# A change to a kernel

A Trainium2 kernel in raw Bass for eight cores. Each change is traced through the code before it is run; then its result is given, and at the end why.

## The inputs

From the reference program:

~~~python
kernel_name = 'mk_macaron_d1_jaxref_r8_61f9f3'
~~~

The reference program's inputs, by name, type and shape, before any split over the cores:

~~~text
L0_attn_hidden_states: float32 [16, 256, 256]
L0_attn_W_in: float32 [256, 1064]
L0_attn_conv_w: float32 [544, 4]
L0_attn_conv_b: float32 [544]
L0_attn_A_log: float32 [8]
L0_attn_D_skip: float32 [8]
L0_attn_dt_bias: float32 [8]
L0_attn_norm_w: float32 [512]
L0_attn_W_out: float32 [512, 256]
L0_ffn_Wg: float32 [2, 256]
L0_ffn_W0a: float32 [512, 256]
L0_ffn_b0a: float32 [512]
L0_ffn_W0b: float32 [256, 512]
L0_ffn_b0b: float32 [256]
L0_ffn_W1a: float32 [512, 256]
L0_ffn_b1a: float32 [512]
L0_ffn_W1b: float32 [256, 512]
L0_ffn_b1b: float32 [256]
~~~

## The kernel

This version passes the check below. Parts that the changes do not touch are left out, as marked.

~~~python
from contextlib import ExitStack
import numpy as np
import concourse.bass as bass
from concourse import mybir
F32 = mybir.dt.float32
BF16 = mybir.dt.bfloat16
F32R = mybir.dt.float32r
ALU = mybir.AluOpType
ACT = mybir.ActivationFunctionType
NCORES = 8
P = 128
BATCH, SEQ, D = 16, 256, 256
NSEQ = BATCH // NCORES
TOKENS = NSEQ * SEQ
TPS = SEQ // P
NTILE = NSEQ * TPS
KD = D // P
FF = 512
NEXP = 2
HT = NEXP * FF // P
NPAIR = HT // 2
DI = 512
NQ = DI // P
NH, HD = 8, 64
NS = 16
TAPS = 4
EPS = 1e-5
TC = TPS * NH
C_ROW, DT_ROW = 32, 64
BC_ROWS = C_ROW + NS
W_BC, W_X, W_G, NWT = 0, 1, 1 + NQ, 1 + 2 * NQ
CONVS = 1 + NQ
Q_B0 = 0
Q_CW = Q_B0 + HT
Q_CB = Q_CW + CONVS * TAPS
Q_DS = Q_CB + CONVS
Q_NW = Q_DS + NQ
Q_DTB = Q_NW + NQ
Q_AL = Q_DTB + NH
Q_END = Q_AL + NH
K_ID = 0
K_TRI = K_ID + 4 * P
K_SUF = K_TRI + P
K_MASK = K_SUF + P
K_FIRST = K_MASK + P
K_END = K_FIRST + 1
A_LOW, A_HIGH = 60.0, 28.7
FAST = 200.0
SPLIT_BY_POOL = (6, 7)
MATRIX_BY_POOL = ((0, 0, 1), (0, 1, 0), (0, 1, 1), (1, 0, 1), (1, 1, 1))
Y_SPLIT_BY_DVE = ((1, 1),)
NORMED_BY_ACT = (3,)
def artanh_series(n):
    nodes = (1 + np.cos(np.pi * (2 * np.arange(n) + 1) / (2 * n))) / 18
    r = np.sqrt(nodes)
    return [float(c) for c in np.linalg.solve(np.vander(nodes, n, increasing=True), 2 * np.arctanh(r) / r)]
NBANK = 8
PSUM_FILLS = [
    [("T", 0), ("L1", 0, 1), ("L1", 0, 2), ("L2", 0, 0, 0), ("L1", 1, 3), ("BC", 0), ("DEC", 0, 0, 1), ("X", 1, 0)],
    [("L1", 0, 0), ("L1", 0, 3), ("L1", 1, 1), ("T", 2), ("DT", 0), ("L2", 1, 1, 1), ("G", 0, 0), ("SB", 1),
     ("SUM", 1), ("O", 0, 1), ("PX", 1, 0), ("HP", 1), ("O", 1, 0), ("L2", 2, 1, 1)],
    [("T", 1), ("L2", 0, 1, 1), ("L2", 1, 0, 0), ("X", 0, 1), ("PX", 0, 1), ("O", 0, 0), ("CPT", 1), ("Y", 1, 0),
     ("L1", 2, 3), ("L2", 2, 1, 0)],
    [("L2", 0, 1, 0), ("L2", 1, 1, 0), ("L2", 1, 0, 1), ("DEC", 0, 1, 1), ("DT", 1), ("X", 1, 1), ("PX", 1, 1),
     ("L1", 2, 0), ("L1", 2, 2), ("O", 1, 1), ("L2", 2, 0, 1), ("L1", 3, 3), ("L2", 3, 1, 1)],
    [("L1", 1, 0), ("L2", 0, 0, 1), ("L1", 1, 2), ("X", 0, 0), ("BC", 1), ("G", 1, 0), ("DEC", 1, 1, 1), ("L1", 2, 1),
     ("Y", 1, 1), ("MS", 1, 0), ("MS", 1, 1), ("L2", 2, 0, 0), ("L1", 3, 2), ("L2", 3, 0, 0)],
    [("SB", 0), ("G", 0, 1), ("CPT", 0), ("Y", 0, 0), ("MS", 0, 0), ("MS", 0, 1)],
    [("SUM", 0), ("DEC", 0, 1, 0), ("DEC", 1, 0, 1), ("DEC", 1, 0, 0), ("T", 4), ("L1", 3, 0), ("L2", 3, 0, 1)],
    [("T", 3), ("DEC", 0, 0, 0), ("PX", 0, 0), ("HP", 0), ("Y", 0, 1), ("G", 1, 1), ("DEC", 1, 1, 0), ("T", 5),
     ("L1", 3, 1), ("L2", 3, 1, 0)],
]
def psum_places():
    return {what: (b, before) for b, fills in enumerate(PSUM_FILLS) for before, what in enumerate(fills)}
WI_PARTS = [slice(KD * P * m, KD * P * n) for m, n in ((W_BC, W_X), (W_X, W_X + 2), (W_X + 2, W_G), (W_G, W_G + 2),
                                                       (W_G + 2, NWT))]
def macaron(nc, x, wa, wb, win, wout, params, consts, wg, bout, out):
    ctx = ExitStack()
    with ctx:
        def sb(name, cols, dt=F32):
            return ctx.enter_context(nc.sbuf_tensor(name, [P, cols], dt))
        def sem(name):
            return ctx.enter_context(nc.semaphore(name))
        X = sb("X", NTILE * D)[:, :].rearrange("p (n d) -> p n d", d=D)
        n_wa, n_wb, n_wi, n_wo = NPAIR * KD * 2 * P, HT * D, NWT * KD * P, NQ * D
        WA = [sb(f"wa_{part}", n_wa, F32R) for part in ("hi", "lo")]
        WB = [sb(f"wb_{part}", n_wb, F32R) for part in ("hi", "lo")]
        WI = [sb(f"wi_{part}", n_wi, F32R) for part in ("hi", "lo")]
        WO = [sb(f"wo_{part}", n_wo, F32R) for part in ("hi", "lo")]
        wa2 = [w[:, :].rearrange("p (m k n) -> p m k n", m=NPAIR, k=KD) for w in WA]
        wb2 = [w[:, :].rearrange("p (k n) -> p k n", k=HT) for w in WB]
        wi2 = [w[:, :].rearrange("p (m k n) -> p m k n", m=NWT, k=KD) for w in WI]
        wo2 = [w[:, :].rearrange("p (k n) -> p k n", k=NQ) for w in WO]
        prm = sb("prm", Q_END)
        cst = sb("cst", K_END)
        ident, ident4 = cst[:, K_ID:K_ID + P], cst[:, K_ID:K_ID + 4 * P]
        bo = sb("bo", NEXP * D)
        wgr = sb("wgr", NEXP * D)
        gprod = [wgr[:, D:2 * D], sb("gprod", D)[:, :]]
        ones = sb("ones", 1)
        stage_ab, stage_io = sb("stage_ab", n_wa + n_wb), sb("stage_io", n_wi + n_wo)
        st_wa, st_wb = stage_ab[:, 0:n_wa], stage_ab[:, n_wa:n_wa + n_wb]
        st_wi, st_wo = stage_io[:, 0:n_wi], stage_io[:, n_wi:n_wi + n_wo]
        def feature_major(place, at):
            return place[:, at:at + NQ * SEQ].rearrange("p (q n) -> p q n", q=NQ)
        n_f = NQ * SEQ
        xs = [feature_major(stage_ab, s * n_f) for s in range(NSEQ)]
        gs = [feature_major(stage_ab, (NSEQ + s) * n_f) for s in range(NSEQ)]
        xd = [feature_major(stage_io, s * n_f) for s in range(NSEQ)]
# ... lines 110 to 112 left out
        NORMS = 3 * NSEQ
# ... lines 114 to 118 left out
        NFF = 2 * NSEQ
# ... lines 120 to 139 left out
        M = [sb(f"M{c}", NH * P) for c in range(TPS)]
# ... lines 141 to 147 left out
        bank = [ctx.enter_context(nc.psum_tensor(f"bank{n}", [P, 512], F32)) for n in range(NBANK)]
# ... lines 149 to 151 left out
        fills_done = [0] * NBANK
        def fill(pe, *what):
            b, before = place[what]
            assert fills_done[b] == before
            fills_done[b] += 1
            if before:
                pe.wait_ge(free[b], before)
            return bank[b], full[b]
        def filling(*what):
            b, _ = place[what]
            return bank[b], full[b]
        def filled(eng, *what):
            b, before = place[what]
            eng.wait_ge(full[b], before + 1)
            return bank[b], free[b]
        def emptied(eng, *what):
            b, before = place[what]
            eng.wait_ge(free[b], before + 1)
        s_x = [sem(f"x_in{n}") for n in range(NTILE)]
        s_wa = [sem(f"wa_in{p}") for p in range(NPAIR)]
        s_wb = [sem(f"wb_in{e}") for e in range(NEXP)]
        s_wi, s_wo, s_prm, s_id, s_cst, s_bo, s_wg, s_out = (sem(n) for n in (
            "wi_in", "wo_in", "params_in", "identity_in", "consts_in", "biases_in", "gate_in", "stored"))
        wa_split, wi_split, wo_split = ([sem(f"{w}_{part}_done") for part in ("hi", "lo")] for w in ("wa", "wi", "wo"))
        wb_hi_done, wb_lo_done = sem("wb_hi_done"), [sem(f"wb_lo{e}_done") for e in range(NEXP)]
        ones_set, bias_set, gate_set, wo_scaled = (sem(n) for n in ("ones_set", "bias_set", "gate_set", "wo_scaled"))
        ln = {e: sem(f"norm_{e}") for e in ("bn", "mv", "veps", "rstd", "shift0", "shift", "xn", "xn_act", "xhi")}
        ff = {e: sem(f"ffn_{e}") for e in ("dot", "masks", "hhi", "hlo", "hlo_pool", "xb0", "xb1", "xb")}
        dt = {e: sem(f"dt_{e}") for e in ("rows", "av", "clip0", "clip1", "eA", "e", "step", "dA")}
        mx = {e: sem(f"mix_{e}") for e in (
            "acc", "tap", "bc", "silu", "xd", "bwcp", "m", "m_pool", "yg", "sq", "yhi", "ssq0", "ylo", "ylo_dve", "ssq", "yr")}
        def product(pe, dst, lhs, rhs, ks, low_rhs=None, begin=True, end=True):
            passes = [(k, a, b) for k in ks for a, b in ((0, 0), (0, 1), (1, 0))]
            if low_rhs:
                passes.sort(key=lambda kab: kab[2])
            for n, (k, a, b) in enumerate(passes):
                if low_rhs and b and not passes[n - 1][2]:
                    low_rhs()
                ins = pe.matmul(dst, lhs(a, k), rhs(b, k), start=begin and n == 0,
                                stop=end and n == len(passes) - 1)
            return ins
        def pool_start(g):
            g.memset(warm, 1.0).then_inc(ones_set, 1)
            g.memset(ones[:, :], 1.0).then_inc(ones_set, 1)
            g.memset(mhalf[:, :], -0.5).then_inc(ones_set, 1)
            g.memset(cpt[:, :], 0.0).then_inc(ones_set, 1)
        def pe_warm(pe, n):
            if n == 0:
                pe.wait_ge(ones_set, 1)
            pe.matmul(bank[NBANK - 1][:, 0:SEQ], warm[:, 0:P], warm, start=True, stop=True)
        def act_warm(a):
            a.wait_ge(ones_set, 2)
            a.activation(ssq[0][:, 0:1], ones[:, :], ACT.Gelu)
        def act_wa_hi(a, p):
            a.wait_ge(s_wa[p], 16)
            cols = slice(p * n_wa // NPAIR, (p + 1) * n_wa // NPAIR)
            a.activation(WA[0][:, cols], st_wa[:, cols], ACT.Copy).then_inc(wa_split[0], 1)
        def dve_wa_lo(v, p):
            v.wait_ge(wa_split[0], p + 1)
            cols = slice(p * n_wa // NPAIR, (p + 1) * n_wa // NPAIR)
            v.tensor_tensor(WA[1][:, cols], st_wa[:, cols], WA[0][:, cols].bitcast(F32),
                            ALU.subtract).then_inc(wa_split[1], 1)
        def act_wb_hi(a, n):
            a.wait_ge(s_wb[n // 2], 16)
            cols = slice(n * n_wb // 4, (n + 1) * n_wb // 4)
            a.activation(WB[0][:, cols], st_wb[:, cols], ACT.Copy).then_inc(wb_hi_done, 1)
        def wb_lo(eng, n):
            eng.wait_ge(wb_hi_done, n + 1)
            cols = slice(n * n_wb // 4, (n + 1) * n_wb // 4)
            eng.tensor_tensor(WB[1][:, cols], st_wb[:, cols], WB[0][:, cols].bitcast(F32),
                              ALU.subtract).then_inc(wb_lo_done[n // 2], 1)
        def act_wi_hi(a, n):
            a.wait_ge(s_wi, 16)
            cols = WI_PARTS[n]
            a.activation(WI[0][:, cols], st_wi[:, cols], ACT.Copy).then_inc(wi_split[0], 1)
        def pool_wi_lo(g, n):
            g.wait_ge(wi_split[0], n + 1)
            cols = WI_PARTS[n]
            g.tensor_tensor(WI[1][:, cols], st_wi[:, cols], WI[0][:, cols].bitcast(F32),
                            ALU.subtract).then_inc(wi_split[1], 1)
        def pool_wo_scale(g):
            g.wait_ge(s_prm, 16)
            g.wait_ge(s_wo, 16)
            w = st_wo.rearrange("p (q d) -> p q d", q=NQ)
            g.tensor_tensor(w, w, prm[:, Q_NW:Q_NW + NQ].unsqueeze(2).broadcast_to([P, NQ, D]), ALU.mult).then_inc(wo_scaled, 1)
        def act_wo_hi(a):
            a.wait_ge(wo_scaled, 1)
            for n in range(2):
                cols = slice(n * n_wo // 2, (n + 1) * n_wo // 2)
                ins = a.activation(WO[0][:, cols], st_wo[:, cols], ACT.Copy)
            ins.then_inc(wo_split[0], 1)
        def pool_wo_lo(g):
            g.wait_ge(wo_split[0], 1)
            g.tensor_tensor(WO[1][:, :], st_wo, WO[0][:, :].bitcast(F32), ALU.subtract).then_inc(wo_split[1], 1)
        def pool_gate(g):
            g.wait_ge(s_wg, 16)
            g.tensor_tensor(wgr[:, 0:D], wgr[:, 0:D], wgr[:, D:2 * D], ALU.subtract).then_inc(gate_set, 1)
        def pool_bias_rows(g):
            g.wait_ge(s_bo, 16)
            g.tensor_tensor(bo[:, 0:D], bo[:, 0:D], bo[:, D:2 * D], ALU.subtract).then_inc(bias_set, 1)
            g.wait_ge(bias_set, 1)
            g.tensor_scalar(bo[:, D:2 * D], bo[:, D:2 * D], 0.5, None, ALU.mult).then_inc(bias_set, 1)
        def dve_stats(v, n, t):
            layer, s = divmod(n, NSEQ)
            if layer == 0:
                v.wait_ge(s_x[s * TPS + t], 16)
            elif layer == 1:
                combined(v, s, t)
            else:
                emptied(v, "O", s, t)
            v.bn_stats(st6[:, n, t, :], X[:, s * TPS + t, :]).then_inc(ln["bn"], 1)
        def dve_moments(v, n):
            v.wait_ge(ln["bn"], (n + 1) * TPS)
            for t in range(TPS):
                ins = v.bn_aggr(mv[:, n, t, :], st6[:, n, t, :])
            ins.then_inc(ln["mv"], 1)
        def dve_veps(v, n):
            v.wait_ge(ln["mv"], n + 1)
            v.tensor_scalar(veps[:, n, :], mv[:, n, :, 1], EPS, None, ALU.add).then_inc(ln["veps"], 1)
        def pool_rstd(g, n):
            if n == 0:
                g.wait_ge(ones_set, 3)
            g.wait_ge(ln["veps"], n + 1)
            g.tensor_tensor(rstd[:, n, :], veps[:, n, :], mhalf[:, :], ALU.pow).then_inc(ln["rstd"], 1)
        def pool_shift(g, n):
            g.wait_ge(ln["rstd"], n + 1)
            g.tensor_tensor(veps[:, n, :], mv[:, n, :, 0], rstd[:, n, :], ALU.mult).then_inc(ln["shift0"], 1)
            g.wait_ge(ln["shift0"], len([m for m in NORMED_BY_ACT if m <= n]))
            g.tensor_scalar(veps[:, n, :], veps[:, n, :], -1.0, None, ALU.mult).then_inc(ln["shift"], 1)
        def act_normed(a, n):
            s = n % NSEQ
            a.wait_ge(ln["shift"], len([m for m in NORMED_BY_ACT if m <= n]))
            for t in range(TPS):
                a.activation(xn[s][:, t, :], X[:, s * TPS + t, :], ACT.Identity, bias=veps[:, n, t:t + 1],
                             scale=rstd[:, n, t:t + 1]).then_inc(ln["xn_act"], 1)
        def normed_there(eng, n, t):
            by_act = len([m for m in NORMED_BY_ACT if m <= n])
            if n in NORMED_BY_ACT:
                eng.wait_ge(ln["xn_act"], (by_act - 1) * TPS + t + 1)
            else:
                eng.wait_ge(ln["xn"], (n - by_act) * TPS + t + 1)
        def dve_normed(v, n):
            s = n % NSEQ
            v.wait_ge(ln["rstd"], n + 1)
            for t in range(TPS):
                v.tensor_scalar(xn[s][:, t, :], X[:, s * TPS + t, :], mv[:, n, t, 0:1], rstd[:, n, t:t + 1],
                                ALU.subtract, ALU.mult).then_inc(ln["xn"], 1)
        def pe_turn(pe, n):
            s = n % NSEQ
            dst, done = fill(pe, "T", n)
            if n == 0:
                pe.wait_ge(s_id, 16)
            for t in range(TPS):
                normed_there(pe, n, t)
                for k in range(KD):
                    ins = pe.transpose(dst[:, k * SEQ + t * P:k * SEQ + (t + 1) * P], xn[s][:, t, k * P:(k + 1) * P],
                                       ident)
            ins.then_inc(done, 1)
        def act_xt_hi(a, n):
            src, _ = filled(a, "T", n)
            a.activation(xt[n % NSEQ][0].rearrange("p k n -> p (k n)"), src[:, :], ACT.Copy).then_inc(ln["xhi"], 1)
        def dve_xt_lo(v, n):
            v.wait_ge(ln["xhi"], n + 1)
            src, done = filled(v, "T", n)
            v.tensor_tensor(xt[n % NSEQ][1].rearrange("p k n -> p (k n)"), src[:, :],
                            xt[n % NSEQ][0].rearrange("p k n -> p (k n)").bitcast(F32),
                            ALU.subtract).then_inc(done, 1)
        def pe_by_xt(pe, n, dst, lhs):
            return product(pe, dst, lhs, lambda a, k: xt[n % NSEQ][a][:, k, :], range(KD),
                           low_rhs=lambda: emptied(pe, "T", n))
        def dve_gate(v, j):
            f, s = divmod(j, NSEQ)
            if j == 0:
                v.wait_ge(gate_set, 1)
            else:
                v.wait_ge(ff["dot"], j)
            normed_there(v, 2 * f * NSEQ + s, TPS - 1)
            for t in range(TPS):
                ins = v.scalar_tensor_tensor(out=gprod[t], in0=xn[s][:, t, :], scalar=1.0, in1=wgr[:, 0:D],
                                             op0=ALU.mult, op1=ALU.mult, accum_out=gdot[:, j, t:t + 1])
            ins.then_inc(ff["dot"], 1)
        def dve_masks(v, j):
            v.wait_ge(ff["dot"], j + 1)
            v.tensor_scalar(m0h[:, j, :], gdot[:, j, :], 0.0, 0.5, ALU.is_ge, ALU.mult)
            v.tensor_scalar(m1h[:, j, :], gdot[:, j, :], 0.0, 0.5, ALU.is_lt, ALU.mult).then_inc(ff["masks"], 1)
        def pe_first(pe, j, p):
            f, s = divmod(j, NSEQ)
            dst, done = fill(pe, "L1", j, p)
            norm = 2 * f * NSEQ + s
            pe.wait_ge(ln["xhi"], norm + 1)
            if j < NSEQ:
                pe.wait_ge(wa_split[1], p + 1)
            for m in range(2):
                ins = pe_by_xt(pe, norm, dst[:, m * SEQ:(m + 1) * SEQ], lambda a, k: wa2[a][:, p, k, m * P:(m + 1) * P])
            ins.then_inc(done, 1)
        def act_hidden(a, j, p):
            n = j * NPAIR + p
            src, done = filled(a, "L1", j, p)
            if j == 0:
                a.wait_ge(s_prm, 16)
            if n >= 2:
                hidden_split(a, n - 2)
            func = ACT.Gelu if p < NPAIR // NEXP else ACT.Relu
            for m in range(2):
                ins = a.activation(hidf[n % 2][:, m, :], src[:, m * SEQ:(m + 1) * SEQ], func,
                                   bias=prm[:, Q_B0 + 2 * p + m:Q_B0 + 2 * p + m + 1])
            ins.then_inc(done, 1)
        def act_hidden_hi(a, j, p):
            n = j * NPAIR + p
            emptied(a, "L1", j, p)
            a.activation(hid[j % NSEQ][0][:, 2 * p:2 * p + 2, :], hidf[n % 2], ACT.Copy).then_inc(ff["hhi"], 1)
        def hidden_lo(eng, j, p):
            n = j * NPAIR + p
            eng.wait_ge(ff["hhi"], n + 1)
            done = ff["hlo_pool"] if n in SPLIT_BY_POOL else ff["hlo"]
            eng.tensor_tensor(hid[j % NSEQ][1][:, 2 * p:2 * p + 2, :], hidf[n % 2],
                              hid[j % NSEQ][0][:, 2 * p:2 * p + 2, :].bitcast(F32), ALU.subtract).then_inc(done, 1)
        def hidden_split(eng, n):
            by_pool = len([m for m in SPLIT_BY_POOL if m <= n])
            if n in SPLIT_BY_POOL:
                eng.wait_ge(ff["hlo_pool"], by_pool)
            else:
                eng.wait_ge(ff["hlo"], n + 1 - by_pool)
        def pe_second(pe, j, t, p):
            s = j % NSEQ
            e, at = divmod(p, NPAIR // NEXP)
            if at == 0:
                dst, done = fill(pe, "L2", j, t, e)
            else:
                dst, done = filling("L2", j, t, e)
            if j < NSEQ:
                pe.wait_ge(wb_lo_done[e], 2)
            hidden_split(pe, j * NPAIR + p)
            ins = product(pe, dst[:, 0:D], lambda a, k: hid[s][a][:, k, t * P:(t + 1) * P],
                          lambda a, k: wb2[a][:, k, :], range(2 * p, 2 * p + 2), begin=(at == 0),
                          end=(at == NPAIR // NEXP - 1))
            if at == NPAIR // NEXP - 1:
                ins.then_inc(done, 1)
        def pool_bias(g, j):
            g.wait_ge(bias_set, 2)
            if j:
                for t in range(TPS):
                    combined(g, j - 1, t)
            for t in range(TPS):
                if j < NSEQ:
                    g.wait_ge(s_x[j * TPS + t], 16)
                else:
                    emptied(g, "O", j - NSEQ, t)
            g.tensor_tensor(xb[:, :, :], X[:, (j % NSEQ) * TPS:(j % NSEQ + 1) * TPS, :],
                            bo[:, D:2 * D].unsqueeze(1).broadcast_to([P, TPS, D]), ALU.add).then_inc(ff["xb1"], 1)
        def pool_bias_chosen(g, j):
            g.wait_ge(bias_set, 2)
            g.wait_ge(ff["masks"], j + 1)
            if j:
                g.wait_ge(ff["xb"], j)
            g.tensor_tensor(bsel[:, :, :], bo[:, 0:D].unsqueeze(1).broadcast_to([P, TPS, D]),
                            m0h[:, j, :].unsqueeze(2).broadcast_to([P, TPS, D]), ALU.mult).then_inc(ff["xb0"], 1)
        def pool_bias_sum(g, j):
            g.wait_ge(ff["xb0"], j + 1)
            g.wait_ge(ff["xb1"], j + 1)
            g.tensor_tensor(xb[:, :, :], xb[:, :, :], bsel[:, :, :], ALU.add).then_inc(ff["xb"], 1)
# ... lines 413 to 419 left out
        def dve_add(v, j, t):
            src, done = filled(v, "L2", j, t, 1)
            emptied(v, "L2", j, t, 0)
            v.scalar_tensor_tensor(out=X[:, (j % NSEQ) * TPS + t, :], in0=src[:, 0:D], scalar=m1h[:, j, t:t + 1],
                                   in1=part[:, t, :], op0=ALU.mult, op1=ALU.add).then_inc(done, 1)
        def combined(eng, j, t):
            emptied(eng, "L2", j, t, NEXP - 1)
        def pe_project(pe, s, dst, tile):
            pe.wait_ge(ln["xhi"], NSEQ + s + 1)
            return pe_by_xt(pe, NSEQ + s, dst, lambda a, k: wi2[a][:, tile, k, :])
        def pe_bcdt(pe, s):
            dst, done = fill(pe, "BC", s)
            pe.wait_ge(wi_split[1], 1)
            pe_project(pe, s, dst[:, 0:SEQ], W_BC).then_inc(done, 1)
        def pe_pair(pe, s, what, pair):
            dst, done = fill(pe, what, s, pair)
            first = (W_X if what == "X" else W_G) + 2 * pair
            pe.wait_ge(wi_split[1], 2 + pair + (2 if what == "G" else 0))
            for m in range(2):
                ins = pe_project(pe, s, dst[:, m * SEQ:(m + 1) * SEQ], first + m)
            ins.then_inc(done, 1)
        def conv_source(n, src):
            if n == 0:
                return slice(0, BC_ROWS), src[0:BC_ROWS, 0:SEQ]
            m = (n - 1) % 2
            return slice(0, P), src[:, m * SEQ:(m + 1) * SEQ]
        def conv_slot(s, n):
            return ("BC", s) if n == 0 else ("X", s, (n - 1) // 2)
        def act_conv(a, s, n):
            src, _ = filled(a, *conv_slot(s, n))
            r, rows = conv_source(n, src)
            w = Q_CW + n * TAPS + TAPS - 1
            a.activation(acc[s][r, n, :], rows, ACT.Identity, bias=prm[r, Q_CB + n:Q_CB + n + 1],
                         scale=prm[r, w:w + 1]).then_inc(mx["acc"], 1)
        def dve_tap(v, s, n, back):
            per_bank = 2 * (TAPS - 1) - 1
# ... lines 456 to 467 left out
        def act_silu_bc(a, s):
            emptied(a, "BC", s)
            if s:
                filled(a, "SB", s - 1)
            a.activation(bt[0:NS, :], acc[s][0:NS, 0, :], ACT.Silu)
            a.activation(ct[0:NS, :], acc[s][C_ROW:C_ROW + NS, 0, :], ACT.Silu).then_inc(mx["bc"], 1)
        def act_silu_x(a, s, pair):
            emptied(a, "X", s, pair)
            a.activation(xs[s][:, 2 * pair:2 * pair + 2, :], acc[s][:, 2 * pair + 1:2 * pair + 3, :],
                         ACT.Silu).then_inc(mx["silu"], 1)
        def act_gate(a, s, pair):
            src, done = filled(a, "G", s, pair)
            a.activation(gs[s][:, 2 * pair:2 * pair + 2, :].rearrange("p q n -> p (q n)"), src[:, :],
                         ACT.Silu).then_inc(done, 1)
        def pool_skip(g, s):
            g.wait_ge(mx["silu"], 2 * s + 2)
            g.tensor_tensor(xd[s][:, :, :], xs[s][:, :, :],
                            prm[:, Q_DS:Q_DS + NQ].unsqueeze(2).broadcast_to([P, NQ, SEQ]), ALU.mult).then_inc(mx["xd"], 1)
        def row(s):
            v, a, u, q = (dtv[s][:, n * TC:(n + 1) * TC] for n in range(4))
            dA, dtt, upto, after = (dec[s][:, k, :, :].rearrange("p c h -> p (c h)") for k in range(4))
            return v, a, u, q, dA, dtt, upto, after
        def by_head(ap):
            return ap.rearrange("p (n h) -> p n h", h=NH)
        def per_head(ap):
            return ap.unsqueeze(1).broadcast_to([P, TPS, NH])
        def act_dt_rows(a, s):
            src, _ = filled(a, "BC", s)
            a.activation(dt_rows[0:NH, :], src[DT_ROW:DT_ROW + NH, 0:SEQ], ACT.Copy).then_inc(dt["rows"], 1)
        def pe_dt(pe, s):
            dst, done = fill(pe, "DT", s)
            pe.wait_ge(dt["rows"], s + 1)
            for c in range(TPS):
                ins = pe.transpose(dst[:, c * NH:(c + 1) * NH], dt_rows[0:NH, c * P:(c + 1) * P], ident[0:NH, 0:NH])
            ins.then_inc(done, 1)
        def dve_dt_raw(v, s):
            r = row(s)[0]
            src, done = filled(v, "DT", s)
            v.tensor_tensor(by_head(r), by_head(src[:, 0:TC]), per_head(prm[:, Q_DTB:Q_DTB + NH]),
                            ALU.add).then_inc(done, 1)
        def dve_dt_abs(v, s):
            r, a = row(s)[0:2]
            emptied(v, "DT", s)
            v.scalar_tensor_tensor(out=a, in0=r, scalar=-1.0, in1=r, op0=ALU.mult, op1=ALU.max).then_inc(dt["av"], 1)
        def dve_clip(v):
            v.wait_ge(s_prm, 16)
            v.tensor_scalar(eA[:, 0:NH], prm[:, Q_AL:Q_AL + NH], A_LOW, None, ALU.min)
            v.tensor_scalar(eA[:, NH:2 * NH], prm[:, Q_AL:Q_AL + NH], A_LOW, 0.0, ALU.subtract,
                            ALU.max).then_inc(dt["clip0"], 1)
            v.wait_ge(dt["clip0"], 1)
            v.tensor_scalar(eA[:, NH:2 * NH], eA[:, NH:2 * NH], A_HIGH, None, ALU.min).then_inc(dt["clip1"], 1)
        def act_clip(a):
            a.wait_ge(dt["clip1"], 1)
            a.activation(eA[:, 2 * NH:4 * NH], eA[:, 0:2 * NH], ACT.Exp).then_inc(dt["eA"], 1)
        def act_e(a, s):
            _, av, _, _, _, _, e, _ = row(s)
            a.wait_ge(dt["av"], s + 1)
            a.activation(e, av, ACT.Exp, scale=-1.0).then_inc(dt["e"], 1)
        SERIES = artanh_series(5)
        DT_STEPS = 8 + len(SERIES)
# ... lines 528 to 559 left out
        def dt_done(eng, s):
            eng.wait_ge(dt["step"], (s + 1) * DT_STEPS)
        def act_dA(a, s):
            av, dA = row(s)[1], row(s)[4]
            dt_done(a, s)
            a.wait_ge(s_cst, 16)
            a.activation(dA, av, ACT.Exp, bias=cst[:, K_FIRST:K_FIRST + 1], scale=-1.0).then_inc(dt["dA"], 1)
        def pe_sums(pe, s):
            a = row(s)[1]
# ... lines 569 to 571 left out
            pe.matmul(dst[:, 0:TC], cst[:, K_TRI:K_TRI + P], a, start=True, stop=True)
            pe.matmul(dst[:, TC:2 * TC], cst[:, K_SUF:K_SUF + P], a, start=True, stop=True).then_inc(done, 1)
        def act_decays(a, s):
            src, done = filled(a, "SUM", s)
            a.activation(dec[s][:, 2:4, :, :].rearrange("p k c h -> p (k c h)"), src[:, 0:2 * TC], ACT.Exp,
                         scale=-1.0).then_inc(done, 1)
        def pe_bc(pe, s):
            dst, done = fill(pe, "SB", s)
            pe.wait_ge(mx["bc"], s + 1)
            for c in range(TPS):
                here = slice(c * P, (c + 1) * P)
                pe.matmul(dst[:, here], bt[0:NS, here], ct[0:NS, here], start=True, stop=True)
            for c, src in enumerate((bt, ct)):
                ins = pe.transpose(dst[:, SEQ + c * NS:SEQ + (c + 1) * NS], src[0:NS, c * P:(c + 1) * P],
                                   ident[0:NS, 0:NS])
            ins.then_inc(done, 1)
        def act_bc(a, s):
            src, done = filled(a, "SB", s)
            a.activation(sbct[s][:, :], src[:, 0:SEQ + TPS * NS], ACT.Copy).then_inc(done, 1)
        def pe_decay(pe, s, c, half):
            dst, done = fill(pe, "DEC", s, c, half)
            pe.wait_ge(dt["dA"], s + 1)
            for h in range(4):
                ins = pe.transpose(dst[:, h * P:(h + 1) * P],
                                   dec[s][:, 0, c, 4 * half + h:4 * half + h + 1].broadcast_to([P, P]), ident)
            ins.then_inc(done, 1)
        def dve_scan(v, s, c, half):
            src, done = filled(v, "DEC", s, c, half)
            if s:
                matrix_there(v, s - 1, c, half)
            v.tensor_tensor_scan(decay[c][half][:, :], src[:, :], ident4, 0.0, ALU.mult, ALU.add).then_inc(done, 1)
        def matrix_there(eng, s, c, half):
            before = [(s2, c2, h) for s2 in range(NSEQ) for c2 in range(TPS) for h in range(2) if (s2, c2, h) <= (s, c, half)]
            by_pool = len([m for m in before if m in MATRIX_BY_POOL])
            if (s, c, half) in MATRIX_BY_POOL:
                eng.wait_ge(mx["m_pool"], by_pool)
            else:
                eng.wait_ge(mx["m"], len(before) - by_pool)
        def matrix(eng, s, c, half):
            emptied(eng, "SB", s)
            emptied(eng, "DEC", s, c, half)
            if s:
                filled(eng, "Y", s - 1, c)
            eng.tensor_tensor(M[c][:, half * 4 * P:(half + 1) * 4 * P].rearrange("p (h t) -> p h t", h=4),
                              decay[c][half][:, :].rearrange("p (h t) -> p h t", h=4),
                              sbct[s][:, c * P:(c + 1) * P].unsqueeze(1).broadcast_to([P, 4, P]),
                              ALU.mult).then_inc(mx["m_pool" if (s, c, half) in MATRIX_BY_POOL else "m"], 1)
        def pe_px(pe, s, c):
            dst, done = fill(pe, "PX", s, c)
            pe.wait_ge(mx["silu"], 2 * s + 2)
            for q in range(NQ):
                ins = pe.transpose(dst[:, q * P:(q + 1) * P], xs[s][:, q, c * P:(c + 1) * P], ident)
            ins.then_inc(done, 1)
        def dve_xdt(v, s, c):
# ... lines 626 to 628 left out
            v.tensor_tensor(xdt[c][:, :].rearrange("p (h d) -> p h d", h=NH),
                            src[:, :].rearrange("p (h d) -> p h d", h=NH),
                            dec[s][:, 1, c, :].unsqueeze(2).broadcast_to([P, NH, HD]), ALU.mult).then_inc(done, 1)
        def pool_scaled_bc(g, s):
            emptied(g, "SB", s)
# ... lines 634 to 642 left out
        def by_pair(q):
            return slice(q * P // NQ, (q + 1) * P // NQ)
        def pe_state(pe, s):
            dst, done = fill(pe, "HP", s)
            pe.wait_ge(mx["bwcp"], s + 1)
            emptied(pe, "PX", s, 0)
            for q in range(NQ):
                ins = pe.matmul(dst[by_pair(q), 0:P], bw[:, by_pair(q)], xdt[0][:, q * P:(q + 1) * P], start=True, stop=True)
            ins.then_inc(done, 1)
        def dve_state(v, s):
            src, done = filled(v, "HP", s)
            if s:
                filled(v, "Y", s - 1, 1)
            v.tensor_tensor(hst[:, :], src[:, 0:P], cst[:, K_MASK:K_MASK + P], ALU.mult).then_inc(done, 1)
        def pe_cpt(pe, s):
            dst, done = fill(pe, "CPT", s)
            pe.wait_ge(mx["bwcp"], s + 1)
            pe.transpose(dst[:, 0:P], cp[:, :], ident).then_inc(done, 1)
        def act_cpt(a, s):
            src, done = filled(a, "CPT", s)
            if s:
                filled(a, "Y", s - 1, 1)
            if s == 0:
                a.wait_ge(ones_set, 4)
            for q in range(NQ):
                ins = a.activation(cpt[by_pair(q), q * P:(q + 1) * P], src[by_pair(q), 0:P], ACT.Copy)
            ins.then_inc(done, 1)
        def pe_y(pe, s, c):
            dst, done = fill(pe, "Y", s, c)
            emptied(pe, "PX", s, c)
            for half in range(2):
                matrix_there(pe, s, c, half)
            if c:
                emptied(pe, "HP", s)
                emptied(pe, "CPT", s)
            if c:
                pe.matmul(dst[:, :], hst[:, :], cpt[:, :], start=True, stop=False, skip_group_check=True)
            for q in range(NQ):
                cols = slice(q * P, (q + 1) * P)
                for h in range(2):
                    ins = pe.matmul(dst[h * HD:(h + 1) * HD, cols], xdt[c][:, (2 * q + h) * HD:(2 * q + h + 1) * HD],
                                    M[c][:, (2 * q + h) * P:(2 * q + h + 1) * P], start=(c == 0), stop=True,
                                    skip_group_check=True)
            ins.then_inc(done, 1)
        def dve_skip(v, s, c):
# ... lines 688 to 693 left out
        def dve_gated(v, s, c):
            y4 = yg[c][:, :].rearrange("p (q t) -> p q t", q=NQ)
            emptied(v, "G", s, 0)
            emptied(v, "G", s, 1)
            emptied(v, "Y", s, c)
            v.tensor_tensor(y4, y4, gs[s][:, :, c * P:(c + 1) * P], ALU.mult).then_inc(mx["yg"], 1)
        def act_y_hi(a, s, c):
            a.wait_ge(mx["yg"], s * TPS + c + 1)
            a.activation(y2[c][0][:, :], yg[c][:, :], ACT.Copy).then_inc(mx["yhi"], 1)
        def act_square(a, s, c):
            a.wait_ge(mx["yg"], s * TPS + c + 1)
            if s == 0:
                a.wait_ge(wo_split[1], 1)
            a.activation(sq[c], yg[c][:, :], ACT.Square).then_inc(mx["sq"], 1)
        def y_lo(eng, s, c):
            eng.wait_ge(mx["yhi"], s * TPS + c + 1)
            eng.tensor_tensor(y2[c][1][:, :], yg[c][:, :], y2[c][0][:, :].bitcast(F32),
                              ALU.subtract).then_inc(mx["ylo_dve" if (s, c) in Y_SPLIT_BY_DVE else "ylo"], 1)
        def y_split(eng, s, c):
            by_dve = len([m for m in Y_SPLIT_BY_DVE if m <= (s, c)])
            if (s, c) in Y_SPLIT_BY_DVE:
                eng.wait_ge(mx["ylo_dve"], by_dve)
            else:
                eng.wait_ge(mx["ylo"], s * TPS + c + 1 - by_dve)
        def pool_squares(g, s, c):
            n = s * TPS + c
            g.wait_ge(mx["sq"], n + 1)
            g.tensor_tensor(sq[c][:, 0:2 * P], sq[c][:, 0:2 * P], sq[c][:, 2 * P:4 * P], ALU.add).then_inc(mx["ssq0"], 1)
            g.wait_ge(mx["ssq0"], n + 1)
            g.tensor_tensor(ssq[c][:, :], sq[c][:, 0:P], sq[c][:, P:2 * P], ALU.add).then_inc(mx["ssq"], 1)
        def pe_ms(pe, s, c):
            dst, done = fill(pe, "MS", s, c)
            pe.wait_ge(ones_set, 3)
            pe.wait_ge(mx["ssq"], s * TPS + c + 1)
            pe.matmul(dst[:, 0:1], ssq[c][:, :], ones[:, :], start=True, stop=True).then_inc(done, 1)
        def pe_out(pe, s, c):
            dst, done = fill(pe, "O", s, c)
            pe.wait_ge(wo_split[1], 1)
            y_split(pe, s, c)
            product(pe, dst[:, 0:D], lambda a, k: y2[c][a][:, k * P:(k + 1) * P], lambda a, k: wo2[a][:, k, :],
                    range(NQ)).then_inc(done, 1)
        def dve_mean_square(v, s, c):
            n = s * TPS + c
            src, done = filled(v, "MS", s, c)
            v.tensor_scalar(yv[:, n:n + 1], src[:, 0:1], 1.0 / DI, EPS, ALU.mult, ALU.add).then_inc(done, 1)
        def pool_rms(g, s, c):
            n = s * TPS + c
            emptied(g, "MS", s, c)
            g.tensor_tensor(yr[:, n:n + 1], yv[:, n:n + 1], mhalf[:, 0:1], ALU.pow).then_inc(mx["yr"], 1)
        def dve_final(v, s, c):
            n = s * TPS + c
            src, done = filled(v, "O", s, c)
            v.wait_ge(mx["yr"], n + 1)
            v.scalar_tensor_tensor(out=X[:, n, :], in0=src[:, 0:D], scalar=yr[:, n:n + 1], in1=X[:, n, :],
                                   op0=ALU.mult, op1=ALU.add).then_inc(done, 1)
        block = ctx.enter_context(nc.Block())
        @block.sync
        def _(sp):
            xv = x.rearrange("(n p) d -> n p d", p=P)
            ov = out.rearrange("(n p) d -> n p d", p=P)
            pair = n_wa // NPAIR
            for t in range(TPS):
                sp.dma_start(X[:, t, :], xv[t]).then_inc(s_x[t], 16)
            sp.dma_start(st_wa[:, 0:pair], wa[:, 0:pair]).then_inc(s_wa[0], 16)
            sp.dma_start(cst[:, 0:P], consts[:, 0:P]).then_inc(s_id, 16)
            sp.dma_start(st_wa[:, pair:2 * pair], wa[:, pair:2 * pair]).then_inc(s_wa[1], 16)
            sp.dma_start(prm[:, :], params).then_inc(s_prm, 16)
            for n in range(TPS, NTILE):
                sp.dma_start(X[:, n, :], xv[n]).then_inc(s_x[n], 16)
            for p in range(2, NPAIR):
                sp.dma_start(st_wa[:, p * pair:(p + 1) * pair], wa[:, p * pair:(p + 1) * pair]).then_inc(s_wa[p], 16)
            sp.dma_start(wgr[:, :], wg).then_inc(s_wg, 16)
            for e in range(NEXP):
                half = slice(e * n_wb // NEXP, (e + 1) * n_wb // NEXP)
                sp.dma_start(st_wb[:, half], wb[:, half]).then_inc(s_wb[e], 16)
            sp.dma_start(bo[:, :], bout).then_inc(s_bo, 16)
            sp.dma_start(st_wi, win).then_inc(s_wi, 16)
            sp.dma_start(cst[:, P:K_END], consts[:, P:K_END]).then_inc(s_cst, 16)
            sp.dma_start(st_wo, wout).then_inc(s_wo, 16)
            for n in range(NTILE):
                combined(sp, NSEQ + n // TPS, n % TPS)
                sp.dma_start(ov[n], X[:, n, :]).then_inc(s_out, 16)
            sp.wait_ge(s_out, 16 * NTILE)
        @block.tensor
        def _(pe):
            for n in range(19):
                pe_warm(pe, n)
            pe_turn(pe, 0)
            for n in range(19, 23):
                pe_warm(pe, n)
            pe_first(pe, 0, 0)
            pe_first(pe, 0, 1)
            pe_first(pe, 0, 3)
            pe_turn(pe, 1)
            pe_first(pe, 0, 2)
            pe_second(pe, 0, 1, 0)
            pe_first(pe, 1, 0)
            pe_second(pe, 0, 1, 1)
            pe_second(pe, 0, 0, 0)
            pe_second(pe, 0, 0, 1)
# ... lines 794 to 871 left out
            pe_second(pe, 3, 0, 0)
            pe_second(pe, 3, 1, 1)
            pe_second(pe, 3, 1, 2)
            pe_second(pe, 3, 0, 2)
            pe_second(pe, 3, 0, 1)
            pe_second(pe, 3, 0, 3)
            pe_second(pe, 3, 1, 3)
        @block.scalar
        def _(a):
            act_warm(a)
            act_wa_hi(a, 0)
            act_wa_hi(a, 1)
            act_xt_hi(a, 0)
            act_wa_hi(a, 2)
            act_wa_hi(a, 3)
            act_hidden(a, 0, 0)
            act_hidden_hi(a, 0, 0)
            act_wb_hi(a, 0)
            act_hidden(a, 0, 1)
            act_wb_hi(a, 1)
            act_hidden_hi(a, 0, 1)
            act_xt_hi(a, 1)
            act_wb_hi(a, 2)
            act_hidden(a, 0, 2)
# ... lines 896 to 965 left out
            act_hidden_hi(a, 2, 3)
            act_xt_hi(a, 5)
            act_hidden(a, 3, 0)
            act_hidden_hi(a, 3, 0)
# ... lines 970 to 973 left out
            act_hidden(a, 3, 3)
            act_hidden_hi(a, 3, 3)
        @block.vector
        def _(v):
            dve_stats(v, 0, 0)
            dve_stats(v, 0, 1)
            dve_moments(v, 0)
            dve_veps(v, 0)
            dve_normed(v, 0)
            dve_wa_lo(v, 0)
            dve_stats(v, 1, 0)
            dve_xt_lo(v, 0)
            dve_wa_lo(v, 1)
            dve_wa_lo(v, 2)
            dve_stats(v, 1, 1)
            dve_wa_lo(v, 3)
            dve_moments(v, 1)
            dve_veps(v, 1)
            dve_gate(v, 0)
            dve_masks(v, 0)
            dve_normed(v, 1)
# ... lines 995 to 997 left out
            hidden_lo(v, 0, 1)
            dve_xt_lo(v, 1)
            hidden_lo(v, 0, 2)
            dve_clip(v)
# ... lines 1002 to 1135 left out
            dve_normed(v, 5)
            dve_xt_lo(v, 5)
            dve_gate(v, 3)
            dve_half(v, 2, 1)
# ... lines 1140 to 1146 left out
            dve_half(v, 3, 1)
            hidden_lo(v, 3, 3)
            dve_half(v, 3, 0)
            dve_add(v, 3, 0)
            dve_add(v, 3, 1)
        @block.gpsimd
        def _(g):
            pool_start(g)
            pool_rstd(g, 0)
            pool_gate(g)
            pool_rstd(g, 1)
            pool_bias_rows(g)
            pool_bias(g, 0)
            pool_bias_chosen(g, 0)
            wb_lo(g, 2)
            wb_lo(g, 3)
            pool_bias_sum(g, 0)
            pool_wo_scale(g)
            pool_wi_lo(g, 0)
            pool_wi_lo(g, 1)
            pool_rstd(g, 2)
            pool_bias(g, 1)
            pool_bias_chosen(g, 1)
            pool_bias_sum(g, 1)
            hidden_lo(g, 1, 2)
            hidden_lo(g, 1, 3)
            pool_wi_lo(g, 2)
            pool_wi_lo(g, 3)
            pool_rstd(g, 3)
            pool_shift(g, 3)
            pool_wi_lo(g, 4)
            pool_scaled_bc(g, 0)
            matrix(g, 0, 0, 1)
            matrix(g, 0, 1, 0)
            pool_skip(g, 0)
            matrix(g, 0, 1, 1)
            pool_wo_lo(g)
            pool_squares(g, 0, 0)
            y_lo(g, 0, 0)
            pool_squares(g, 0, 1)
            y_lo(g, 0, 1)
            pool_rms(g, 0, 0)
            pool_rms(g, 0, 1)
            pool_scaled_bc(g, 1)
            matrix(g, 1, 0, 1)
            pool_rstd(g, 4)
            pool_skip(g, 1)
            pool_bias(g, 2)
            matrix(g, 1, 1, 1)
            y_lo(g, 1, 0)
            pool_squares(g, 1, 0)
            pool_squares(g, 1, 1)
            pool_rms(g, 1, 0)
            pool_bias_chosen(g, 2)
            pool_rms(g, 1, 1)
            pool_rstd(g, 5)
            pool_bias_sum(g, 2)
            pool_bias_chosen(g, 3)
            pool_bias(g, 3)
            pool_bias_sum(g, 3)
def kernel(**inputs):
# ... lines 1208 to 1211 left out
    def tiles(w, k):
        return w.reshape(k, P, -1).transpose(1, 0, 2)
    def flat(w):
        return np.ascontiguousarray(w.reshape(P, -1))
    def rows(v):
        return np.broadcast_to(v.reshape(1, -1), (P, v.size))
    def by_column_tile(w, width):
        return tiles(w, KD).reshape(P, KD, -1, width).transpose(0, 2, 1, 3)
    wa = flat(by_column_tile(np.concatenate([a["ffn_W0a"], a["ffn_W1a"]]).T, 2 * P))
# ... lines 1221 to 1225 left out
    first[:, DT_ROW:DT_ROW + NH] = w[:, 2 * DI + 2 * NS:]
    win = flat(by_column_tile(np.concatenate([first, w[:, DI:2 * DI], w[:, 0:DI]], axis=1), P))
    wout = flat(tiles(a["attn_W_out"], NQ))
    prm = np.zeros((P, Q_END), f)
    prm[:, Q_B0:Q_B0 + HT] = np.concatenate([a["ffn_b0a"], a["ffn_b1a"]]).reshape(HT, P).T
    cw, cb = a["attn_conv_w"], a["attn_conv_b"]
    for n in range(CONVS):
        for at, lo, hi in ([(0, DI, DI + NS), (C_ROW, DI + NS, DI + 2 * NS)] if n == 0 else
                           [(0, (n - 1) * P, n * P)]):
            prm[at:at + hi - lo, Q_CW + n * TAPS:Q_CW + (n + 1) * TAPS] = cw[lo:hi]
            prm[at:at + hi - lo, Q_CB + n] = cb[lo:hi]
    prm[:, Q_DS:Q_DS + NQ] = np.repeat(a["attn_D_skip"], HD).reshape(NQ, P).T
    prm[:, Q_NW:Q_NW + NQ] = a["attn_norm_w"].reshape(NQ, P).T
    prm[:, Q_DTB:Q_DTB + NH] = rows(a["attn_dt_bias"])
    prm[:, Q_AL:Q_AL + NH] = rows(a["attn_A_log"])
    bout = np.ascontiguousarray(np.concatenate([rows(a["ffn_b0b"]), rows(a["ffn_b1b"])], axis=1))
    wg = np.ascontiguousarray(rows(a["ffn_Wg"]))
    cst = np.zeros((P, K_END), f)
    cst[:, K_ID:K_ID + 4 * P] = np.tile(np.eye(P, dtype=f), (1, 4))
    cst[:, K_TRI:K_TRI + P] = np.triu(np.ones((P, P), f))
    cst[:, K_SUF:K_SUF + P] = np.tril(np.ones((P, P), f), -1)
    cst[:, K_MASK:K_MASK + P] = np.tile(np.kron(np.eye(NH // NQ, dtype=f), np.ones((NS, HD), f)), (NQ, 1))
    cst[0, K_FIRST] = -FAST
    x = a["attn_hidden_states"].reshape(NCORES, TOKENS, D)
    shared = {"wa": wa, "wb": wb, "win": win, "wout": wout, "prm": prm, "cst": cst, "wg": wg, "bout": bout}
    nc = bacc.Bacc("TRN2", target_bir_lowering=False, num_devices=NCORES)
    args = [nc.dram_tensor("in_x", (TOKENS, D), F32, kind="ExternalInput").ap()]
    args += [nc.dram_tensor(f"in_{n}", v.shape, F32, kind="ExternalInput").ap() for n, v in shared.items()]
    out = nc.dram_tensor("out_0", (TOKENS, D), F32, kind="ExternalOutput").ap()
    macaron(nc, *args, out)
    each = [dict({f"in_{n}": v for n, v in shared.items()}, in_x=np.ascontiguousarray(x[c])) for c in range(NCORES)]
    r = run_bass_kernel_spmd(nc, each, core_ids=list(range(NCORES)))
    return np.concatenate([r.results[c]["out_0"] for c in range(NCORES)]).reshape(BATCH, SEQ, D)
~~~

## The check

Each version is built for the chip and then run in the instruction-level simulator with its race detector on. The run must end, and the outputs must be finite and agree with the reference within bounds. A version can fail by a data race, a semaphore race, a deadlock, NaN or inf, wrong values, a read of memory that it has not written, or a refusal by the build. The simulator fills memory that was never written with NaN and refuses most reads of bytes that still belong to an earlier tile.

## Change 1, to the kernel above

~~~diff
--- before.py
+++ after.py
@@ -39,7 +39,7 @@
 Q_AL = Q_DTB + NH
 Q_END = Q_AL + NH
 K_ID = 0
-K_TRI = K_ID + 4 * P
+K_TRI = K_ID + P
 K_SUF = K_TRI + P
 K_MASK = K_SUF + P
 K_FIRST = K_MASK + P
@@ -65,7 +65,7 @@
      ("L1", 2, 0), ("L1", 2, 2), ("O", 1, 1), ("L2", 2, 0, 1), ("L1", 3, 3), ("L2", 3, 1, 1)],
     [("L1", 1, 0), ("L2", 0, 0, 1), ("L1", 1, 2), ("X", 0, 0), ("BC", 1), ("G", 1, 0), ("DEC", 1, 1, 1), ("L1", 2, 1),
      ("Y", 1, 1), ("MS", 1, 0), ("MS", 1, 1), ("L2", 2, 0, 0), ("L1", 3, 2), ("L2", 3, 0, 0)],
-    [("SB", 0), ("G", 0, 1), ("CPT", 0), ("Y", 0, 0), ("MS", 0, 0), ("MS", 0, 1)],
+    [("WG",), ("SB", 0), ("G", 0, 1), ("CPT", 0), ("Y", 0, 0), ("MS", 0, 0), ("MS", 0, 1)],
     [("SUM", 0), ("DEC", 0, 1, 0), ("DEC", 1, 0, 1), ("DEC", 1, 0, 0), ("T", 4), ("L1", 3, 0), ("L2", 3, 0, 1)],
     [("T", 3), ("DEC", 0, 0, 0), ("PX", 0, 0), ("HP", 0), ("Y", 0, 1), ("G", 1, 1), ("DEC", 1, 1, 0), ("T", 5),
      ("L1", 3, 1), ("L2", 3, 1, 0)],
@@ -93,11 +93,12 @@
         wo2 = [w[:, :].rearrange("p (k n) -> p k n", k=NQ) for w in WO]
         prm = sb("prm", Q_END)
         cst = sb("cst", K_END)
-        ident, ident4 = cst[:, K_ID:K_ID + P], cst[:, K_ID:K_ID + 4 * P]
+        ident = cst[:, K_ID:K_ID + P]
+        ident4 = sb("ident4", 4 * P)[:, :]
         bo = sb("bo", NEXP * D)
-        wgr = sb("wgr", NEXP * D)
-        gprod = [wgr[:, D:2 * D], sb("gprod", D)[:, :]]
-        ones = sb("ones", 1)
+        wg_row, wgr = sb("gprod", NEXP * D), sb("wgr", D)
+        gprod = [wg_row[:, t * D:(t + 1) * D] for t in range(TPS)]
+        ones, ones_row = sb("ones", 1), sb("ones_row", P)
         stage_ab, stage_io = sb("stage_ab", n_wa + n_wb), sb("stage_io", n_wi + n_wo)
         st_wa, st_wb = stage_ab[:, 0:n_wa], stage_ab[:, n_wa:n_wa + n_wb]
         st_wi, st_wo = stage_io[:, 0:n_wi], stage_io[:, n_wi:n_wi + n_wo]
@@ -174,7 +175,8 @@
             "wi_in", "wo_in", "params_in", "identity_in", "consts_in", "biases_in", "gate_in", "stored"))
         wa_split, wi_split, wo_split = ([sem(f"{w}_{part}_done") for part in ("hi", "lo")] for w in ("wa", "wi", "wo"))
         wb_hi_done, wb_lo_done = sem("wb_hi_done"), [sem(f"wb_lo{e}_done") for e in range(NEXP)]
-        ones_set, bias_set, gate_set, wo_scaled = (sem(n) for n in ("ones_set", "bias_set", "gate_set", "wo_scaled"))
+        ones_set, bias_set, gate_row_set, ident4_set, wo_scaled = (sem(n) for n in (
+            "ones_set", "bias_set", "gate_row_set", "ident4_set", "wo_scaled"))
         ln = {e: sem(f"norm_{e}") for e in ("bn", "mv", "veps", "rstd", "shift0", "shift", "xn", "xn_act", "xhi")}
         ff = {e: sem(f"ffn_{e}") for e in ("dot", "masks", "hhi", "hlo", "hlo_pool", "xb0", "xb1", "xb")}
         dt = {e: sem(f"dt_{e}") for e in ("rows", "av", "clip0", "clip1", "eA", "e", "step", "dA")}
@@ -194,11 +196,16 @@
             g.memset(warm, 1.0).then_inc(ones_set, 1)
             g.memset(ones[:, :], 1.0).then_inc(ones_set, 1)
             g.memset(mhalf[:, :], -0.5).then_inc(ones_set, 1)
+            g.memset(ones_row[0:1, :], 1.0).then_inc(ones_set, 1)
             g.memset(cpt[:, :], 0.0).then_inc(ones_set, 1)
         def pe_warm(pe, n):
             if n == 0:
                 pe.wait_ge(ones_set, 1)
             pe.matmul(bank[NBANK - 1][:, 0:SEQ], warm[:, 0:P], warm, start=True, stop=True)
+        def act_first_loads(a):
+            a.dma_start(cst[:, 0:P], consts[:, 0:P]).then_inc(s_id, 16)
+            a.dma_start(st_wa[:, 0:n_wa // NPAIR], wa[:, 0:n_wa // NPAIR]).then_inc(s_wa[0], 16)
+            a.dma_start(prm[:, :], params).then_inc(s_prm, 16)
         def act_warm(a):
             a.wait_ge(ones_set, 2)
             a.activation(ssq[0][:, 0:1], ones[:, :], ACT.Gelu)
@@ -243,9 +250,17 @@
         def pool_wo_lo(g):
             g.wait_ge(wo_split[0], 1)
             g.tensor_tensor(WO[1][:, :], st_wo, WO[0][:, :].bitcast(F32), ALU.subtract).then_inc(wo_split[1], 1)
-        def pool_gate(g):
-            g.wait_ge(s_wg, 16)
-            g.tensor_tensor(wgr[:, 0:D], wgr[:, 0:D], wgr[:, D:2 * D], ALU.subtract).then_inc(gate_set, 1)
+        def dve_gate_row(v):
+            v.wait_ge(s_wg, 16)
+            v.tensor_tensor(wg_row[0:1, 0:D], wg_row[0:1, 0:D], wg_row[0:1, D:2 * D], ALU.subtract).then_inc(gate_row_set, 1)
+        def pe_gate_rows(pe):
+            dst, done = fill(pe, "WG")
+            pe.wait_ge(ones_set, 4)
+            pe.wait_ge(gate_row_set, 1)
+            pe.matmul(dst[:, 0:D], ones_row[0:1, :], wg_row[0:1, 0:D], start=True, stop=True).then_inc(done, 1)
+        def act_gate_rows(a):
+            src, done = filled(a, "WG")
+            a.activation(wgr[:, :], src[:, 0:D], ACT.Copy).then_inc(done, 1)
         def pool_bias_rows(g):
             g.wait_ge(s_bo, 16)
             g.tensor_tensor(bo[:, 0:D], bo[:, 0:D], bo[:, D:2 * D], ALU.subtract).then_inc(bias_set, 1)
@@ -322,7 +337,7 @@
         def dve_gate(v, j):
             f, s = divmod(j, NSEQ)
             if j == 0:
-                v.wait_ge(gate_set, 1)
+                emptied(v, "WG")
             else:
                 v.wait_ge(ff["dot"], j)
             normed_there(v, 2 * f * NSEQ + s, TPS - 1)
@@ -663,7 +678,7 @@
             if s:
                 filled(a, "Y", s - 1, 1)
             if s == 0:
-                a.wait_ge(ones_set, 4)
+                a.wait_ge(ones_set, 5)
             for q in range(NQ):
                 ins = a.activation(cpt[by_pair(q), q * P:(q + 1) * P], src[by_pair(q), 0:P], ACT.Copy)
             ins.then_inc(done, 1)
@@ -754,15 +769,12 @@
             pair = n_wa // NPAIR
             for t in range(TPS):
                 sp.dma_start(X[:, t, :], xv[t]).then_inc(s_x[t], 16)
-            sp.dma_start(st_wa[:, 0:pair], wa[:, 0:pair]).then_inc(s_wa[0], 16)
-            sp.dma_start(cst[:, 0:P], consts[:, 0:P]).then_inc(s_id, 16)
+            sp.dma_start(wg_row[0:1, :], wg).then_inc(s_wg, 16)
             sp.dma_start(st_wa[:, pair:2 * pair], wa[:, pair:2 * pair]).then_inc(s_wa[1], 16)
-            sp.dma_start(prm[:, :], params).then_inc(s_prm, 16)
             for n in range(TPS, NTILE):
                 sp.dma_start(X[:, n, :], xv[n]).then_inc(s_x[n], 16)
             for p in range(2, NPAIR):
                 sp.dma_start(st_wa[:, p * pair:(p + 1) * pair], wa[:, p * pair:(p + 1) * pair]).then_inc(s_wa[p], 16)
-            sp.dma_start(wgr[:, :], wg).then_inc(s_wg, 16)
             for e in range(NEXP):
                 half = slice(e * n_wb // NEXP, (e + 1) * n_wb // NEXP)
                 sp.dma_start(st_wb[:, half], wb[:, half]).then_inc(s_wb[e], 16)
@@ -776,11 +788,12 @@
             sp.wait_ge(s_out, 16 * NTILE)
         @block.tensor
         def _(pe):
-            for n in range(19):
+            for n in range(34):
                 pe_warm(pe, n)
             pe_turn(pe, 0)
-            for n in range(19, 23):
+            for n in range(34, 40):
                 pe_warm(pe, n)
+            pe_gate_rows(pe)
             pe_first(pe, 0, 0)
             pe_first(pe, 0, 1)
             pe_first(pe, 0, 3)
@@ -878,11 +891,13 @@
             pe_second(pe, 3, 1, 3)
         @block.scalar
         def _(a):
+            act_first_loads(a)
             act_warm(a)
             act_wa_hi(a, 0)
+            act_xt_hi(a, 0)
             act_wa_hi(a, 1)
-            act_xt_hi(a, 0)
             act_wa_hi(a, 2)
+            act_gate_rows(a)
             act_wa_hi(a, 3)
             act_hidden(a, 0, 0)
             act_hidden_hi(a, 0, 0)
@@ -980,9 +995,10 @@
             dve_moments(v, 0)
             dve_veps(v, 0)
             dve_normed(v, 0)
+            dve_gate_row(v)
             dve_wa_lo(v, 0)
+            dve_xt_lo(v, 0)
             dve_stats(v, 1, 0)
-            dve_xt_lo(v, 0)
             dve_wa_lo(v, 1)
             dve_wa_lo(v, 2)
             dve_stats(v, 1, 1)
@@ -1153,7 +1169,6 @@
         def _(g):
             pool_start(g)
             pool_rstd(g, 0)
-            pool_gate(g)
             pool_rstd(g, 1)
             pool_bias_rows(g)
             pool_bias(g, 0)
@@ -1239,9 +1254,9 @@
     prm[:, Q_DTB:Q_DTB + NH] = rows(a["attn_dt_bias"])
     prm[:, Q_AL:Q_AL + NH] = rows(a["attn_A_log"])
     bout = np.ascontiguousarray(np.concatenate([rows(a["ffn_b0b"]), rows(a["ffn_b1b"])], axis=1))
-    wg = np.ascontiguousarray(rows(a["ffn_Wg"]))
+    wg = a["ffn_Wg"].reshape(1, -1)
     cst = np.zeros((P, K_END), f)
-    cst[:, K_ID:K_ID + 4 * P] = np.tile(np.eye(P, dtype=f), (1, 4))
+    cst[:, K_ID:K_ID + P] = np.eye(P, dtype=f)
     cst[:, K_TRI:K_TRI + P] = np.triu(np.ones((P, P), f))
     cst[:, K_SUF:K_SUF + P] = np.tril(np.ones((P, P), f), -1)
     cst[:, K_MASK:K_MASK + P] = np.tile(np.kron(np.eye(NH // NQ, dtype=f), np.ones((NS, HD), f)), (NQ, 1))
~~~

### Trace

1. The diff in order.
   - `K_TRI` moves from column 512 to 128, so `K_END` becomes 513.
   - `PSUM_FILLS[5]` gains `("WG",)` at index 0.
   - `ident4` becomes its own SBUF tensor of 512 columns.
   - `wg_row` (512 columns, named "gprod") and `wgr` (256) are separate, and `gprod` views `wg_row`.
   - `ones_row` is new.
   - Semaphore `gate_set` goes; `gate_row_set` and `ident4_set` come.
   - `pool_start` gains a fourth memset, `ones_row`; `cpt` becomes the fifth.
   - `act_first_loads` takes three DMAs from sync.
   - `pool_gate` is replaced by `dve_gate_row`, `pe_gate_rows` and `act_gate_rows`.
   - `dve_gate` waits on `emptied(v, "WG")`, and `act_cpt` waits for 5.
   - Sync loads one row of `wg`. PE warms go 19/23 to 34/40.
   - ACT and DVE orders shift, and Pool loses `pool_gate`.
   - On the host, `wg` is (1, 512) and `cst` holds one identity.

2. Constants layout. K_ID=0, K_TRI=128, K_SUF=256, K_MASK=384, K_FIRST=512, K_END=513. The sync DMA `cst[:, P:K_END]` covers 128..512 and ACT's `cst[:, 0:P]` covers 0..127. Host and chip use the same names, so TRI, SUF and MASK arrive where they are read. `ident` reads 0..127, guarded by `s_id`. This closes.

3. Bank 5. `psum_places` gives WG before=0, SB 0 before=1, and G(0,1) before=2. PE calls `pe_gate_rows` ahead of any other bank 5 fill, so `fills_done[5] == 0` holds. `full[5]` becomes 1, ACT waits for 1 and its copy raises `free[5]` to 1. `pe_bc(0)` then waits `free[5] >= 1`. The later fills shift by one consistently, because every wait is computed from `place`. The warm matmuls write bank 7, and `PSUM_FILLS[7]` begins with T 3, a later PE instruction. No conflict appears here.

4. Is the gate row legal and written? DMA writes `wg_row[0:1, 0:512]` from a (1, 512) DRAM tensor. DVE waits `s_wg >= 16` and subtracts columns 256..511 from 0..255 in place on partition 0; both inputs start in quadrant 0. PE waits `ones_set >= 4` and `gate_row_set >= 1`, then multiplies F32 [1,128] by F32 [1,256] into 256 columns of one bank. Output partition p is 1.0 times the row. The Trainium skill (PSUM page) allows up to 512 fp32 columns per matmul and allows a ScalarE read. ACT writes all 128 partitions of `wgr`. This closes.

5. Does `dve_gate(0)` overwrite `gprod[0]`, which is `wg_row[:, 0:D]`, while PE still reads it? `emptied(v, "WG")` waits `free[5] >= 1`. That follows ACT's copy, which follows the matmul's completion. The same wait covers the new read of `wgr`. For j>=1, `ff["dot"] >= j` orders writes to `gprod` after the previous call. Closed by `emptied(v, "WG")`.

6. Semaphore counts. Pool's five memsets increment `ones_set` in order: warm 1, ones 2, mhalf 3, ones_row 4, cpt 5. Waits are 1 (PE warm), 2 (ACT warm), 3 (`pool_rstd`, `pe_ms`), 4 (`pe_gate_rows`) and 5 (`act_cpt`). Each covers its buffer. `s_id`, `s_wa[0]` and `s_prm` each keep one DMA of 16; the issuer changed to ACT, which can issue DMAs. The sync copies are deleted, so no double increment exists.

7. Can the new orders deadlock? ACT: loads, warm, wa_hi 0, xt_hi 0, wa_hi 1, wa_hi 2, gate_rows, wa_hi 3. xt_hi 0 needs T 0, which needs `dve_normed(0)` and `s_id`; DVE runs that before any wait on ACT. DVE then runs gate_row (DMA only), wa_lo 0 (needs wa_hi 0), xt_lo 0 (needs xt_hi 0), and wa_lo 1 and 2. `act_gate_rows` needs PE, which needs `gate_row_set`, T 0 and memsets, all upstream. wa_lo 3 needs wa_hi 3, which follows gate_rows. From other engines, `dve_gate(0)` waits directly only for gate_rows. `pe_first(0,0)` follows `pe_gate_rows` and waits for wa_lo 0 and the hi copy. No cycle.

8. ACT and DVE on T 0: `dve_xt_lo` waits `ln["xhi"] >= 1` before reading bank 0, and `pe_first(0,0)` waits the same. In `product`, `emptied(pe, "T", 0)` guards the low half. The reordering keeps every one of these waits.

9. Who writes `ident4`? Before, it was `cst[:, K_ID:K_ID + 4 * P]`, filled by the two `consts` DMAs. Now it is `ident4 = sb("ident4", 4 * P)[:, :]`, with separate bytes. Searching the added lines: no DMA, memset, copy or activation has `ident4` as output. `ident4_set` is created in the semaphore tuple but no added line increments it or waits on it.

10. Could a left-out line be the writer? The left-out lines belong to the earlier version, where `ident4` named a view of `cst` and `ident4_set` did not exist. The diff shows every changed line, and no insertion writes it. The DMA of `consts` fills `cst` alone. Pool's start writes warm, ones, mhalf, ones_row and cpt. No aliasing can be formed from `sb`, which allocates a distinct tensor.

11. Is it read? `dve_scan(v, s, c, half)` runs `v.tensor_tensor_scan(decay[c][half][:, :], src[:, :], ident4, 0.0, ALU.mult, ALU.add)`. Its waits are `full` of the DEC bank and, for s=1, `matrix_there`. `matrix(g, 0, 0, 1)` in the printed Pool list waits `emptied(eng, "DEC", 0, 0, 1)`, whose increment comes from this scan, so the scan is executed. All 512 columns on 128 partitions of `ident4` are unwritten at that read, for (0,0,1) and each of the eight scans. The simulator's fill leaves the operand's bytes NaN, and nothing replaces them before the scan reads them.

12. Space. `cst` drops 384 columns, `ident4` adds 512, `ones_row` adds 128, and the gate buffers stay at 768 columns: net +256 columns, 1 KiB per partition. The base total cannot be formed from the printed lines, and the growth is small.

13. Weighing. The gate path, bank 5 counts, memset counts and engine orders close. The certain fault on every schedule is the read of `ident4`, whose old source in `cst` was withdrawn without a replacement write. The uninitialised read precedes any NaN in the output, so the forecast is a read of never-written memory, first met at the first `dve_scan`.

Verdict before the run: it reads memory that it has not written, or goes out of bounds (chance of passing: 3 in 100).

### Result

The version read memory that it had not written, or went out of bounds.

~~~text
RuntimeError: Attempt to read data for sbuf tensor ident4 (id: 17) accessed memory that's uninitialized
~~~

## Trying a fix

Steps 9 and 11 found this: the tensor `ident4` that the message names is the operand `dve_scan` reads. A repair can write all 512 columns from `ident` after `s_id` reaches 16 and order the scans behind it; Pool can do this, raising the unused `ident4_set`.

~~~diff
--- before.py
+++ after.py
@@ -251,4 +251,8 @@
             g.wait_ge(wo_split[0], 1)
             g.tensor_tensor(WO[1][:, :], st_wo, WO[0][:, :].bitcast(F32), ALU.subtract).then_inc(wo_split[1], 1)
+        def pool_ident4(g):
+            g.wait_ge(s_id, 16)
+            g.tensor_copy(ident4.rearrange("p (h t) -> p h t", h=4),
+                          ident.unsqueeze(1).broadcast_to([P, 4, P])).then_inc(ident4_set, 1)
         def dve_gate_row(v):
             v.wait_ge(s_wg, 16)
@@ -612,4 +616,5 @@
             ins.then_inc(done, 1)
         def dve_scan(v, s, c, half):
+            v.wait_ge(ident4_set, 1)
             src, done = filled(v, "DEC", s, c, half)
             if s:
@@ -1171,4 +1176,5 @@
             pool_rstd(g, 0)
             pool_rstd(g, 1)
+            pool_ident4(g)
             pool_bias_rows(g)
             pool_bias(g, 0)
~~~

One Pool copy writes four identities over all 512 columns, and every scan waits for its count of 1. The copy waits only for a DMA that ACT issues first, so it adds no cycle, and it adds no SBUF. The new risks are the broadcast source in `tensor_copy` and a fault in the new gate path or left-out aliases that the first error hid. Both look small. Chance of passing: 90 in 100.

The patched version passed the check.

The pass confirms the missing write was the fault: the copy supplies the four identities, and `ident4_set` orders the scans behind it, so the patch cures it. The patched version was not run on a chip. The gate path is kept. Pool takes one more instruction ahead of `pool_bias_rows`; DVE could make the same copy before its first scan. Once the first scan's wait has passed, the later ones add no order.

## Why change 1 failed

A tensor must be written before it is read; the simulator fills memory that was never written with NaN, and its message reports the read of `ident4`. Before the change, `ident4` was a view of `cst`, and the two `consts` DMAs wrote its bytes.

A chip would be harmed too: by the code the scan adds `ident4` at every element, so leftover SBUF contents would enter `decay`, the matrices `M` and the output.

The trace in hindsight. Steps 9 to 11 decided it: no writer of `ident4`, an unused `ident4_set`, and a scan that must execute. Recounted, `K_END` is 513 against 897 before, a drop of 384 columns; with 512 and 128 added, the net is 256 columns or 1 KiB, and there are eight scans. Step 10 covers the left-out lines by the diff being complete, which the message bears out. The pass of the patched version, which keeps the gate path, the bank 5 fills, the `ones_set` counts and the new orders, settles those doubts for the simulator only.

To carry over. When a view into a DMA-loaded constants tensor becomes a tensor of its own, find the instruction that writes the new tensor and the wait that orders its first reader. A semaphore that is declared but neither incremented nor waited on can point at a missing writer.
